# Retimed projection schedule of a decoder-layer kernel: order of the first key and query slots, lags of the high and low splits, and order of the weight pieces

A Trainium2 kernel in raw Bass, reviewed for correctness before it was run.

## The reference

~~~python
import numpy as np
import jax
import jax.numpy as jnp
def _softmax(x, axis=-1):
    return jax.nn.softmax(x, axis=axis)
def _gelu(x):
    return jax.nn.gelu(x, approximate=True)
def _silu(x):
    return jax.nn.silu(x)
def _sigmoid(x):
    return jax.nn.sigmoid(x)
def _layernorm(x, axis=-1, eps=1e-05):
    m = jnp.mean(x, axis=axis, keepdims=True)
    v = jnp.var(x, axis=axis, keepdims=True)
    return (x - m) / jnp.sqrt(v + eps)
def _scatter_add(tgt, idx, src, axis=0):
    return tgt.at[idx].add(src)
def _segment_sum(src, seg, n):
    return jax.ops.segment_sum(src, seg, n)
kernel_name = 'mk_decoder_postln_d1_seqx_r8_d68129'
def setup_inputs(seed: int=0):
    np.random.seed(seed)
    _w = jnp.asarray
    def _rec_inputs():
        import jax
        import jax.numpy as jnp
        _rk = jax.random.key(seed)
        x = 7.22e-05 + 1 * jax.random.normal(jax.random.fold_in(_rk, 1), (4, 256, 256), jnp.float32)
        _lenS = 256 - jax.random.randint(jax.random.fold_in(_rk, 7), (4,), 0, max(1, 256 // 4) + 1, jnp.int32)
        _lenS2 = 256 - jax.random.randint(jax.random.fold_in(_rk, 8), (4,), 0, max(1, 256 // 4) + 1, jnp.int32)
        _ctx_1024P = jax.random.normal(jax.random.fold_in(_rk, 11), (4, 16, 128), jnp.float32)
        _ctx_1024c = jax.random.dirichlet(jax.random.fold_in(_rk, 511), 0.3 * jnp.ones((16,), jnp.float32), (4, 256))
        _ctx_1024t = jnp.einsum('bsk,bkd->bsd', _ctx_1024c, _ctx_1024P)
        _ctx_1024t = _ctx_1024t * jax.lax.rsqrt(jnp.mean(jnp.square(_ctx_1024t)) + 1e-12) * 0.953939
        ctx_1024 = 2.81802e-05 + 1.00001 * (_ctx_1024t + 0.3 * jax.random.normal(jax.random.fold_in(_rk, 611), (4, 256, 128), jnp.float32))
        return (x, ctx_1024)
    x, ctx_1024 = _rec_inputs()
    def _L0_attn_setup():
        import jax, jax.numpy as jnp
        import numpy as np
        B, T, C = (1, 512, 256)
        H, HK, D = (16, 4, 128)
        W = 128
        THETA = 10000.0
        def sine_table(features, length, max_timescale):
            fraction = jnp.arange(0, features, 2, dtype=jnp.float32) / features
            timescale = max_timescale ** fraction
            ang = jnp.arange(length, dtype=jnp.float32)[:, None] / timescale[None, :]
            ang = jnp.concatenate([ang, ang], axis=-1)
            return (jnp.sin(ang), jnp.cos(ang))
        def rotate_half(x):
            x1, x2 = jnp.split(x, 2, axis=-1)
            return jnp.concatenate([-x2, x1], axis=-1)
        def apply_rope(u, sin, cos):
            return u * cos[None, :, None, :] + rotate_half(u) * sin[None, :, None, :]
        key = jax.random.key(seed)
        ks = jax.random.split(key, 5)
        std = 0.02
        return {'x': jax.random.normal(ks[0], (B, T, C), jnp.float32), 'q_kernel': jax.random.normal(ks[1], (C, H * D), jnp.float32) * std, 'k_kernel': jax.random.normal(ks[2], (C, HK * D), jnp.float32) * std, 'v_kernel': jax.random.normal(ks[3], (C, HK * D), jnp.float32) * std, 'out_kernel': jax.random.normal(ks[4], (H * D, C), jnp.float32) * std}
    _L0_attn_all = _L0_attn_setup()
    _L0_attn_in = {k: v for k, v in _L0_attn_all.items() if k in ('q_kernel', 'k_kernel', 'v_kernel', 'out_kernel')}
    del _L0_attn_all
    def _L0_xattn_setup():
        import jax, jax.numpy as jnp
        import numpy as np
        key = jax.random.key(seed)
        ks = jax.random.split(key, 6)
        B, L, N, C, D = (8, 64, 256, 128, 128)
        return {'teacher_logits': jax.random.normal(ks[0], (B, L, N), dtype=jnp.float32), 'teacher_features': jax.random.normal(ks[1], (B, N, C), dtype=jnp.float32), 'Wq': jax.random.normal(ks[2], (D, C), dtype=jnp.float32) * (1.0 / np.sqrt(C)), 'bq': jnp.zeros((D,), dtype=jnp.float32), 'Wk': jax.random.normal(ks[3], (D, C), dtype=jnp.float32) * (1.0 / np.sqrt(C)), 'bk': jnp.zeros((D,), dtype=jnp.float32)}
    _L0_xattn_all = _L0_xattn_setup()
    _L0_xattn_in = {k: v for k, v in _L0_xattn_all.items() if k in ('Wq', 'bq', 'Wk', 'bk')}
    del _L0_xattn_all
    def _L0_ffn_setup():
        import jax, jax.numpy as jnp
        import numpy as np
        D_MODEL, D_FF, NS, NR, KR = (256, 176, 2, 16, 4)
        B, S = (4, 256)
        def _moe_forward(u, shared_w1, shared_b1, shared_w2, shared_b2, routed_w1, routed_b1, routed_w2, routed_b2, centroids, bias):
            b, s, d = u.shape
            flat = u.reshape(-1, d)
            T = flat.shape[0]
            h = jax.nn.relu(jnp.einsum('td,ndf->ntf', flat, shared_w1) + shared_b1[:, None, :])
            shared_out = jnp.einsum('ntf,nfd->td', h, shared_w2) + shared_b2.sum(0)
            out = flat + shared_out
            scores = jax.nn.sigmoid(flat @ centroids.T) + bias
            vals, idx = jax.lax.top_k(scores, KR)
            gating = jnp.zeros_like(scores).at[jnp.arange(T)[:, None], idx].set(vals)
            gating = gating / jnp.clip(gating.sum(-1, keepdims=True), 1e-08)
            def step(acc, ew):
                w1, b1, w2, b2, g = ew
                hj = jax.nn.relu(flat @ w1 + b1)
                yj = hj @ w2 + b2
                return (acc + yj * g[:, None], None)
            rout0 = jnp.zeros_like(flat)
            rout, _ = jax.lax.scan(step, rout0, (routed_w1, routed_b1, routed_w2, routed_b2, gating.T))
            return (out + rout).reshape(b, s, d)
        key = jax.random.key(seed)
        ks = jax.random.split(key, 10)
        s1 = 1.0 / np.sqrt(D_MODEL)
        s2 = 1.0 / np.sqrt(D_FF)
        return {'u': jax.random.normal(ks[0], (B, S, D_MODEL), dtype=jnp.float32), 'shared_w1': jax.random.normal(ks[1], (NS, D_MODEL, D_FF), dtype=jnp.float32) * s1, 'shared_b1': jnp.zeros((NS, D_FF), dtype=jnp.float32), 'shared_w2': jax.random.normal(ks[2], (NS, D_FF, D_MODEL), dtype=jnp.float32) * s2, 'shared_b2': jnp.zeros((NS, D_MODEL), dtype=jnp.float32), 'routed_w1': jax.random.normal(ks[3], (NR, D_MODEL, D_FF), dtype=jnp.float32) * s1, 'routed_b1': jnp.zeros((NR, D_FF), dtype=jnp.float32), 'routed_w2': jax.random.normal(ks[4], (NR, D_FF, D_MODEL), dtype=jnp.float32) * s2, 'routed_b2': jnp.zeros((NR, D_MODEL), dtype=jnp.float32), 'centroids': jax.random.normal(ks[5], (NR, D_MODEL), dtype=jnp.float32) * s1, 'bias': jnp.zeros((NR,), dtype=jnp.float32)}
    _L0_ffn_all = _L0_ffn_setup()
    _L0_ffn_in = {k: v for k, v in _L0_ffn_all.items() if k in ('shared_w1', 'shared_b1', 'shared_w2', 'shared_b2', 'routed_w1', 'routed_b1', 'routed_w2', 'routed_b2', 'centroids', 'bias')}
    del _L0_ffn_all
    return {'x': x, 'ctx_1024': ctx_1024, 'L0_attn_q_kernel': _L0_attn_in['q_kernel'], 'L0_attn_k_kernel': _L0_attn_in['k_kernel'], 'L0_attn_v_kernel': _L0_attn_in['v_kernel'], 'L0_attn_out_kernel': _L0_attn_in['out_kernel'], 'L0_xattn_Wq': _L0_xattn_in['Wq'], 'L0_xattn_bq': _L0_xattn_in['bq'], 'L0_xattn_Wk': _L0_xattn_in['Wk'], 'L0_xattn_bk': _L0_xattn_in['bk'], 'L0_ffn_shared_w1': _L0_ffn_in['shared_w1'], 'L0_ffn_shared_b1': _L0_ffn_in['shared_b1'], 'L0_ffn_shared_w2': _L0_ffn_in['shared_w2'], 'L0_ffn_shared_b2': _L0_ffn_in['shared_b2'], 'L0_ffn_routed_w1': _L0_ffn_in['routed_w1'], 'L0_ffn_routed_b1': _L0_ffn_in['routed_b1'], 'L0_ffn_routed_w2': _L0_ffn_in['routed_w2'], 'L0_ffn_routed_b2': _L0_ffn_in['routed_b2'], 'L0_ffn_centroids': _L0_ffn_in['centroids'], 'L0_ffn_bias': _L0_ffn_in['bias']}
def reference(x, ctx_1024, L0_attn_q_kernel, L0_attn_k_kernel, L0_attn_v_kernel, L0_attn_out_kernel, L0_xattn_Wq, L0_xattn_bq, L0_xattn_Wk, L0_xattn_bk, L0_ffn_shared_w1, L0_ffn_shared_b1, L0_ffn_shared_w2, L0_ffn_shared_b2, L0_ffn_routed_w1, L0_ffn_routed_b1, L0_ffn_routed_w2, L0_ffn_routed_b2, L0_ffn_centroids, L0_ffn_bias):
    import jax
    import jax.numpy as jnp
    def _L0_attn_ref(x, q_kernel, k_kernel, v_kernel, out_kernel):
        import jax, jax.numpy as jnp
        import numpy as np
        B, T, C = (1, 512, 256)
        H, HK, D = (16, 4, 128)
        W = 128
        THETA = 10000.0
        def sine_table(features, length, max_timescale):
            fraction = jnp.arange(0, features, 2, dtype=jnp.float32) / features
            timescale = max_timescale ** fraction
            ang = jnp.arange(length, dtype=jnp.float32)[:, None] / timescale[None, :]
            ang = jnp.concatenate([ang, ang], axis=-1)
            return (jnp.sin(ang), jnp.cos(ang))
        def rotate_half(x):
            x1, x2 = jnp.split(x, 2, axis=-1)
            return jnp.concatenate([-x2, x1], axis=-1)
        def apply_rope(u, sin, cos):
            return u * cos[None, :, None, :] + rotate_half(u) * sin[None, :, None, :]
        b, t, c = x.shape
        q = jnp.dot(x, q_kernel).reshape(b, t, H, D)
        k = jnp.dot(x, k_kernel).reshape(b, t, HK, D)
        v = jnp.dot(x, v_kernel).reshape(b, t, HK, D)
        sin, cos = sine_table(D, t, THETA)
        q = apply_rope(q, sin, cos)
        k = apply_rope(k, sin, cos)
        rep = H // HK
        k = jnp.repeat(k, rep, axis=2)
        v = jnp.repeat(v, rep, axis=2)
        nb = t // W
        qb = q.reshape(b, nb, W, H, D)
        kb = k.reshape(b, nb, W, H, D)
        vb = v.reshape(b, nb, W, H, D)
        pad = ((0, 0), (1, 0), (0, 0), (0, 0), (0, 0))
        kp = jnp.pad(kb, pad)
        vp = jnp.pad(vb, pad)
        kw = jnp.concatenate([kp[:, :-1], kp[:, 1:]], axis=2)
        vw = jnp.concatenate([vp[:, :-1], vp[:, 1:]], axis=2)
        scale = 1.0 / np.sqrt(D)
        scores = jnp.einsum('bnqhd,bnkhd->bnhqk', qb, kw).astype(jnp.float32) * scale
        p = jnp.arange(W)[:, None]
        j = jnp.arange(2 * W)[None, :]
        base = (j >= p) & (j <= p + W)
        blk = jnp.arange(nb)[:, None, None]
        mask = base[None] & ((blk > 0) | (j[None] >= W))
        scores = jnp.where(mask[None, :, None], scores, jnp.float32(-1e+30))
        probs = jax.nn.softmax(scores, axis=-1).astype(v.dtype)
        ob = jnp.einsum('bnhqk,bnkhd->bnqhd', probs, vw)
        out = ob.reshape(b, t, H * D)
        return jnp.dot(out, out_kernel)
    def _L0_xattn_ref(teacher_logits, teacher_features, Wq, bq, Wk, bk):
        import jax, jax.numpy as jnp
        import numpy as np
        query = jnp.einsum('bnc,dc->bnd', teacher_features, Wq) + bq
        key = jnp.einsum('bnc,dc->bnd', teacher_features, Wk) + bk
        energy = jnp.einsum('bnd,bmd->bnm', query, key)
        attention = jax.nn.softmax(energy, axis=-1)
        x_m = jnp.einsum('bln,bmn->blm', teacher_logits, attention)
        return x_m
    def _L0_ffn_ref(u, shared_w1, shared_b1, shared_w2, shared_b2, routed_w1, routed_b1, routed_w2, routed_b2, centroids, bias):
        import jax, jax.numpy as jnp
        import numpy as np
        D_MODEL, D_FF, NS, NR, KR = (256, 176, 2, 16, 4)
        B, S = (4, 256)
        def _moe_forward(u, shared_w1, shared_b1, shared_w2, shared_b2, routed_w1, routed_b1, routed_w2, routed_b2, centroids, bias):
            b, s, d = u.shape
            flat = u.reshape(-1, d)
            T = flat.shape[0]
            h = jax.nn.relu(jnp.einsum('td,ndf->ntf', flat, shared_w1) + shared_b1[:, None, :])
            shared_out = jnp.einsum('ntf,nfd->td', h, shared_w2) + shared_b2.sum(0)
            out = flat + shared_out
            scores = jax.nn.sigmoid(flat @ centroids.T) + bias
            vals, idx = jax.lax.top_k(scores, KR)
            gating = jnp.zeros_like(scores).at[jnp.arange(T)[:, None], idx].set(vals)
            gating = gating / jnp.clip(gating.sum(-1, keepdims=True), 1e-08)
            def step(acc, ew):
                w1, b1, w2, b2, g = ew
                hj = jax.nn.relu(flat @ w1 + b1)
                yj = hj @ w2 + b2
                return (acc + yj * g[:, None], None)
            rout0 = jnp.zeros_like(flat)
            rout, _ = jax.lax.scan(step, rout0, (routed_w1, routed_b1, routed_w2, routed_b2, gating.T))
            return (out + rout).reshape(b, s, d)
        return _moe_forward(u, shared_w1, shared_b1, shared_w2, shared_b2, routed_w1, routed_b1, routed_w2, routed_b2, centroids, bias)
    x = _layernorm(x + _L0_attn_ref(x, L0_attn_q_kernel, L0_attn_k_kernel, L0_attn_v_kernel, L0_attn_out_kernel), axis=-1)
    x = _layernorm(x + _L0_xattn_ref(x, ctx_1024, L0_xattn_Wq, L0_xattn_bq, L0_xattn_Wk, L0_xattn_bk), axis=-1)
    x = _layernorm(x + _L0_ffn_ref(x, L0_ffn_shared_w1, L0_ffn_shared_b1, L0_ffn_shared_w2, L0_ffn_shared_b2, L0_ffn_routed_w1, L0_ffn_routed_b1, L0_ffn_routed_w2, L0_ffn_routed_b2, L0_ffn_centroids, L0_ffn_bias), axis=-1)
    return x
_drawn_inputs = setup_inputs
def setup_inputs(seed=0):
    import zlib
    import numpy as np
    out = dict(_drawn_inputs(seed))
    spreads = {'L0_xattn_bq': (0.0, 0.1),
     'L0_xattn_bk': (0.0, 0.8),
     'L0_ffn_shared_b1': (0.0, 0.1),
     'L0_ffn_shared_b2': (0.0, 0.1),
     'L0_ffn_routed_b1': (0.0, 0.542),
     'L0_ffn_routed_b2': (0.0, 0.368),
     'L0_ffn_bias': (0.0, 0.1)}
    factors = {'L0_attn_q_kernel': 4.944, 'L0_attn_k_kernel': 5.504}
    for name, (base, spread) in spreads.items():
        noise = np.random.default_rng([zlib.crc32(name.encode()), seed]).standard_normal(out[name].shape)
        drawn = base * np.exp(spread * noise) if base else spread * noise
        out[name] = jnp.asarray(drawn.astype(out[name].dtype))
    for name, factor in factors.items():
        out[name] = (out[name] * factor).astype(out[name].dtype)
    return out
~~~

## The kernel before

This version passed the check below.

Parts that the change does not touch are left out, as marked.

~~~python
from contextlib import ExitStack
import itertools
import numpy as np
import concourse.bass as bass
from concourse import mybir
F32 = mybir.dt.float32
F32R = mybir.dt.float32r
ALU = mybir.AluOpType
ACT = mybir.ActivationFunctionType
AX = mybir.AxisListType
P = 128
B, T, C = 4, 256, 256
KC = C // P
TT = T // P
NT = B * TT
H, HK, D = 16, 4, 128
G = H // HK
W = 128
SCALE = float(1.0 / np.sqrt(D))
MASKED = -1e30
CX = 128
CROSS = 2 * D + 64
NS, NR, KR, FF = 2, 16, 4, 176
NE = NS + NR
F = NE * FF
NC = -(-F // P)
LAST = F - (NC - 1) * P
UNGATED = NS * FF // P
TOP = NC - 1
UP_COLS = LAST + NR
DOWN_ROWS = LAST + NR + NS
NI = 2 * NC
AFTER = 3
EPS = 1e-5
THETA = 10000.0
N = B * T
HALF = 512
NEVER = -3e38
FAR = 3e38
I32 = mybir.dt.int32
RSQRT_BITS = 0x5F3759DF
NEWTON = 3
NEWTON_STEPS = 2 + 3 * NEWTON
SLOT_AT = {"q0": -1.5, "k0": -1.25, "q1": -0.75, "q2": -0.5, "q3": 1.75,
           "k1": 2.75, "q4": 4.75, "v1": 5.5, "v0": 6.5, "q5": 7.25, "q6": 7.75, "q7": 11,
           "n": 25.5, "m0": 26.5, "m1": 26.75, "y": 29.35}
WINDOW = -2.5
def in_window(at):
    w = int((at - WINDOW) // H)
    return w, at - H * w
SLOTS = sorted(SLOT_AT, key=lambda s: in_window(SLOT_AT[s])[1])
NSLOT = len(SLOTS)
LATE = [s for s in SLOTS if in_window(SLOT_AT[s])[0] == 1]
FILLS = [(turn, s) for turn in range(B + 1) for s in SLOTS if (turn if s in LATE else turn < B)]
ROPES = [s for s in SLOTS if s[0] in "kq"]
NROPE = len(ROPES)
HALVED = [s for s in ROPES if s != "q7"]
SPLITS = [s for s in SLOTS if s[0] == "v"]
NSPLIT = len(SPLITS)
LAST_M = [s for s in SLOTS if s[0] == "m"][-1]
LAST_V = [s for s in SLOTS if s[0] == "v"][-1]
RING = 2
AHEAD = RING
WORK_AT = {
    "pe": {"score": 0, "slot": 0, "turn": 3, "values0": 7.25, "values1": 9, "out0": 9.25,
           "out1": 11},
    "act": {"next x": 11.6, "slot": 0, "high": 1.2, "exp": 0.74, "probs_hi": 3, "heads_hi0": 7.25, "heads_hi1": 9.25,
            "normed 1": 25.2, "normed 2": 28.95},
    "dve": {"slot": 0, "top": -0.5, "recip": 0.74, "probs_lo": 3, "heads_lo0": 7.25, "heads_lo1": 9,
            "residual": 22.75, "moments 1": 23, "moments 2": 26.75},
    "pool": {"next x": 11.7, "slot": 0, "low": 0.35, "normalise": 0.5, "norm 1": 22.75, "norm 2": 26.75, "keep": 28.75},
}
LATER = {"act": {"y": -0.05}, "dve": {"n": -0.5, "m0": -0.75, "m1": -0.25, "y": -0.25}}
PIECE_NAMES = ["q0", "k", "q1", "q2", "v", "q3", "o0", "o1", "o2", "o3"]
PIECE_AT = dict(zip(PIECE_NAMES, (-2.1, -2.05, -2.0, 2.2, 2.3, 5.4, 6.6, 8.1, 10.1, 12.1)))
ONCE_AT = {
    "pe": {"cross 0": -2.6, "cross 1": -2.4, "energy 0": -2.3, "energy 1": -2.25,
           "attT 0": 1.1, "energy 2": 2.2, "attT 1": 2.6, "energy 3": 3.3, "attT 2": 6.0, "attT 3": 6.9},
    "act": {"cross 0": -2.6, "x": -2.5, "cross 1": -2.4, "e_exp 0": -0.98, "e_exp 1": -0.4, "attT 0": 1.3,
            "attT 1": 2.75, "e_exp 2": 3.1, "e_exp 3": 4.1, "attT 2": 6.2, "attT 3": 7.1},
    "dve": {"cross 0": -2.6, "cross 1": -2.4, "e_top 0": -1.3, "e_top 1": -0.9, "e_rsum 0": -0.85, "e_rsum 1": 0.55,
            "e_top 2": 2.6, "e_rsum 2": 3.3, "e_top 3": 3.55, "e_rsum 3": 4.3},
    "pool": {"x": -2.45, "e_norm 0": -0.85, "e_norm 1": 0.6, "e_norm 2": 3.3, "e_norm 3": 4.4},
}
def window_order(engine):
    events = []
    for work, lag in WORK_AT[engine].items():
        if work in ("high", "low"):
            events += [(SLOT_AT[s] + lag, work, s) for s in HALVED]
        elif work == "slot":
            events += [(SLOT_AT[s] + lag + LATER.get(engine, {}).get(s, 0), work, s) for s in SLOTS if engine != "pool" or s in ROPES]
        elif work in ("residual", "keep") or " " in work:
            events.append((lag, work, 0))
        elif work[-1] in "01":
            events += [(G * g + lag, work, g) for g in range(HK)]
        else:
            events += [(h + lag, work, h) for h in range(H)]
    turns = [(in_window(at)[1], in_window(at)[0], work, of) for at, work, of in events]
    assert all(window in (0, 1) for _, window, _, _ in turns), engine
    turns += [(at, "once", name, 0) for name, at in ONCE_AT[engine].items()]
    if engine in ("act", "dve"):
        turns += [(PIECE_AT[name], "once", "piece", PIECE_NAMES.index(name)) for name in PIECE_NAMES]
    return [(window, work, of) for _, window, work, of in sorted(turns, key=lambda e: e[0])]
def take_turn(engine, b, windows, doers):
    for window, work, of in window_order(engine):
        if window not in windows:
            continue
        if window == "once":
            doers["once"](work, of)
        else:
            doers[work](b - window, of)
def slot_count(b, s):
    turn = b + (s in LATE)
    if isinstance(turn, int):
        return FILLS.index((turn, s)) + 1
    return NSLOT * turn - len(LATE) + SLOTS.index(s) + 1
def freed_count(b, s):
    turn, n = b + (s in LATE), SLOTS.index(s)
    if isinstance(turn, int):
        before = [i for i, (_, other) in enumerate(FILLS[:slot_count(b, s) - 1]) if (n - SLOTS.index(other)) % 2 == 0]
        return before[-1] + 1 if before else 0
    return NSLOT * turn - len(LATE) + n - 1
def rope_count(b, s):
    return NROPE * b + ROPES.index(s) + 1
def halved_count(b, s):
    return len(HALVED) * b + HALVED.index(s) + 1
def split_count(b, s):
    return NSPLIT * b + SPLITS.index(s) + 1
def head_count(b, h):
    return H * b + h + 1 + AHEAD
def place(engine, name):
    return ORDER[engine].index(name) + 1
def pv_count(b, g, blk):
    return 2 * HK * b + 2 * g + blk + 2
def half_of(i):
    return divmod(i, NC)
def rows_of(i):
    return LAST if i % NC == TOP else P
def up_cols(c):
    return UP_COLS if c == TOP else P
def down_rows(c):
    return DOWN_ROWS if c == TOP else P
def is_top(i):
    return i % NC == TOP
def nth_up(i):
    return i - i // NC
def step_of(u):
    return u + u // (NC - 1)
NU = 2 * (NC - 1)
def split_place(c):
    return 1 if c == TOP else c + 2
def gate_count(i):
    h, c = half_of(i)
    return h * (NC - UNGATED) + c - UNGATED + 1
def gate_parts(i):
    c = i % NC
    parts, row, end = [], max(c * P, NS * FF), c * P + rows_of(i)
    while row < end:
        expert = row // FF
        stop = min(end, (expert + 1) * FF)
        parts.append((expert - NS, row - c * P, stop - c * P))
        row = stop
    return parts
def down_count(i):
    return i + 1 - (i >= NC)
NORM_TILES = ((0, 4), (4, 6), (6, 7), (7, 8))
NORM_ORDER = [("stats", 0), ("var", 0), ("shift", 0), ("stats", 1), ("var", 1), ("stats", 2), ("shift", 1),
              ("var", 2), ("stats", 3), ("var", 3), ("shift", 2), ("shift", 3)]
STORED_BY_ACT = 6
BY_DVE = (0, 1, 7)
BY_ACT = (2, 3, 4, 5, 6)
def final_count(work, g):
    count = 0
    for w, n in NORM_ORDER:
        a, z = NORM_TILES[n]
        count += {"stats": z - a, "var": z - a, "shift": 2 if n < len(NORM_TILES) - 1 else 1}[w]
        if (w, n) == (work, g):
            return count
def gates_loaded(i):
    return 16 * sum(len(gate_parts(j)) for j in range(i % 3, i + 1, 3) if j % NC >= UNGATED)
def rope_tables():
    fraction = np.arange(0, D, 2, dtype=np.float32) / np.float32(D)
    timescale = np.float32(THETA) ** fraction
    angle = np.arange(T, dtype=np.float32)[:, None] / timescale[None, :]
    cos, sin = np.cos(angle).T, np.sin(angle).T
    cos_t = np.concatenate([cos, cos], 0)
    sin_t = np.concatenate([-sin, sin], 0)
    return cos_t, sin_t
def window_mask():
    p, j = np.arange(W)[:, None], np.arange(2 * W)[None, :]
    return np.where((j >= p) & (j <= p + W), np.float32(0), np.float32(MASKED)).astype(np.float32)
def decoder_layer(nc, x, xt, cross_0, cross_1, pieces, w1, w2, small, tables_c, ident_c, out, gates_d):
    es = ExitStack()
    with es:
        def sb(name, shape, dt=F32, where=es):
            return where.enter_context(nc.sbuf_tensor(name, shape, dt))
        def sem(name):
            return es.enter_context(nc.semaphore(name))
        bank = [es.enter_context(nc.psum_tensor(f"bank{i}", [P, HALF], F32)) for i in range(8)]
        proj_bank, score_bank, prob_bank = bank[0:2], bank[2:4], bank[4:6]
        pv_bank, attn_bank = bank[6], bank[7]
        ident = sb("ident", [P, P])
        res = sb("res", [P, NT, C])
        attT = sb("attT", [P, B, KC, T])
        xln = sb("xln", [P, TT, C])
        x1T = sb("x1T", [P, KC, T])
        moments = sb("moments", [P, TT, 2])
        bn = sb("bn", [P, TT, 6])
        var_eps = sb("var_eps", [P, TT])
        negated = sb("negated", [P, 2, TT])
        newton = sb("newton", [P, 3, TT])
        factor = sb("factor", [P, TT])
        unused = sb("unused", [P, 1])
        q_lo = sb("q_lo", [P, 4, 2, W], F32R)
        small_sb = sb("small_sb", [P, NC + NR])
        b1_cols, gbias_sb = small_sb[:, 0:NC], small_sb[:, NC:NC + NR]
        ntop = sb("ntop", [P, 2, 2])
        psums = sb("psums", [P, RING, 2])
        rsums = sb("rsums", [P, RING, 2])
        ln_stats = sb("ln_stats", [P, NT, 6])
        ln_mv = sb("ln_mv", [P, NT, 2])
        ln_eps = sb("ln_eps", [P, 1])
        ln_shift = sb("ln_shift", [P, NT])
        ln_std = sb("ln_std", [P, NT])
        ln_rstd = sb("ln_rstd", [P, NT])
        HT = NT // 2
        SC = NR + 4
        sig = sb("sig", [P, HT, NR])
        choice = sb("choice", [P, HT, SC])
        taken = sb("taken", [P, HT, SC])
        best = sb("best", [P, HT, 8])
        chosen = sb("chosen", [P, HT, NR])
        gate_sum = sb("gate_sum", [P, HT])
        gate_rsum = sb("gate_rsum", [P, HT])
        gates = sb("gates", [P, 2, LAST + HT * (NR + NS)])
        att = ExitStack()
        to_256 = sb("to_256", [P, 24])
        stage = sb("stage", [P, 4, 1024], F32, att)
        wq_hi = sb("wq_hi", [P, KC, H * D], F32R, att)
        wq_lo = sb("wq_lo", [P, KC, H * D], F32R, att)
        wk_hi = sb("wk_hi", [P, KC, HK * D], F32R, att)
        wk_lo = sb("wk_lo", [P, KC, HK * D], F32R, att)
        wv_hi = sb("wv_hi", [P, KC, HK * D], F32R, att)
        wv_lo = sb("wv_lo", [P, KC, HK * D], F32R, att)
        xraw = sb("xraw", [P, KC, T], F32, att)
        xT_hi = sb("xT_hi", [P, KC, T], F32R, att)
        xT_lo = sb("xT_lo", [P, KC, T], F32R, att)
        tables = sb("tables", [P, 2 * HALF], F32, att)
        cos_t, sin_t, mask = tables[:, 0:T], tables[:, T:2 * T], tables[:, 2 * T:2 * T + 2 * W]
        swapped = sb("swapped", [P, 2, HALF], F32, att)
        by_cos = sb("by_cos", [P, 2, HALF], F32, att)
        q_hi = sb("q_hi", [P, 4, 2, W], F32R, att)
        by_sin = swapped
        queryT = sb("queryT", [P, 4, 2, T], F32, att)
        keyT = sb("keyT", [P, HK, T], F32, att)
        scores = sb("scores", [P, 2, 3 * W], F32, att)
        probs = sb("probs", [P, RING, 3 * W], F32, att)
        nprobs = sb("nprobs", [P, RING, 3 * W], F32, att)
        v_hi = sb("v_hi", [P, TT, HK * D], F32R, att)
        v_lo = sb("v_lo", [P, TT, HK * D], F32R, att)
        pT_hi = sb("pT_hi", [P, 2, 3, G, W], F32R, att)
        pT_lo = sb("pT_lo", [P, 2, 3, G, W], F32R, att)
        oT_hi = sb("oT_hi", [P, 2, HALF], F32R, att)
        oT_lo = sb("oT_lo", [P, 2, HALF], F32R, att)
        cross = ExitStack()
        cross_sb = sb("cross_sb", [P, CROSS + N], F32, cross)
        xwT = cross_sb[:, 0:2 * D].rearrange("p (a d) -> p a d", a=2)
        xb_cols, ctxT = cross_sb[:, 2 * D:2 * D + 2], cross_sb[:, CROSS:CROSS + N]
        xqT = sb("xqT", [P, N], F32, cross)
        xkT = sb("xkT", [P, N], F32, cross)
        e_ntop = sb("e_ntop", [P, B, 2], F32, cross)
        e_exp = sb("e_exp", [P, B, 2, T], F32, cross)
        e_sum = sb("e_sum", [P, B, 2], F32, cross)
        e_rsum = sb("e_rsum", [P, B, 2], F32, cross)
        cross.close()
# ... lines 276 to 290 left out
        EARLY = 9
# ... lines 292 to 302 left out
        GATE_ROWS = slice(LAST, LAST + NR + NS)
# ... lines 304 to 320 left out
        e_normed = sem("e_normed")
        pe, act, dve = sem("pe_step"), sem("act_step"), sem("dve_step")
        gates_out, ld_gates = sem("gates_out"), [sem(f"ld_gates{r}") for r in range(3)]
        top_up_done, logits_out, top_relu_done = sem("top_up_done"), sem("logits_out"), sem("top_relu_done")
# ... lines 325 to 343 left out
        PIECES = [by_name[name] for name in PIECE_NAMES]
        def piece_low(e, name):
            e.wait_ge(w_lo, PIECE_NAMES.index(name) + 1)
        def stage_view(n):
            return stage[:, n % 4, :].rearrange("p (k n) -> p k n", k=PIECES[n][2])
# ... lines 349 to 365 left out
        W_CHUNKS = ((0, UNGATED), (UNGATED, 8), (8, 16), (16, TOP), (TOP, NC))
# ... lines 367 to 372 left out
        Y_PLACE = [(6, 0), (6, 1), (7, 0), (7, 1), (0, 0), (0, 1), (1, 0), (5, 0)]
# ... lines 374 to 387 left out
        E_BANK = [6, 7, 6, 7]
# ... lines 389 to 391 left out
        def _(sp):
# ... lines 393 to 401 left out
            for n in range(4, len(PIECES)):
                piece_low(sp, PIECE_NAMES[n - 4])
                sp.dma_start(stage[:, n % 4, :], pieces[n]).then_inc(ld_stage[n % 4], 16)
            sp.dma_start(res[:], x_tiles).then_inc(ld_res, 16)
# ... lines 406 to 455 left out
        def _(e):
# ... lines 457 to 524 left out
            def down_tiles(i, tiles):
# ... lines 526 to 533 left out
                return mm
            def slot(b, s):
                n, kind, j = SLOTS.index(s), s[0], int(s[1:] or 0)
                o = proj_bank[n % 2]
# ... lines 538 to 591 left out
            def values(b, g, blk):
                e.wait_ge(pT_done, head_count(b, G * g + G - 1))
                e.wait_ge(emptied, slot_count(b, LAST_V))
                if isinstance(b, int) and b == 0 and g == 0 and blk == 0:
                    after("act", "attT 2")
                if not is_last(b, g, blk):
                    e.wait_ge(oT_done, pv_count(b, g, blk) - 1)
# ... lines 599 to 607 left out
            def project_out(b, g, blk):
                if isinstance(b, int) and b == 0 and g == 0 and blk == 0:
                    after("act", "attT 3")
                if g == 0 and blk == 0:
                    e.wait_ge(res_done, b + 1)
# ... lines 613 to 627 left out
            def after(engine, name):
                e.wait_ge({'act': act, 'dve': dve}[engine], place(engine, name))
            def once(work, of):
                if work[:-2] == "cross":
# ... lines 632 to 639 left out
                elif work[:-2] == "energy":
                    c = int(work[-1])
                    after("act", f"xqT {c // 2}"), after("dve", f"xkT {c // 2}")
                    if c < 2:
                        after("dve", f"xkT {c}")
                    else:
                        after("act", f"attT {c - 2}")
                    for t in range(TT):
                        r = slice(c * T + t * P, c * T + (t + 1) * P)
# ... lines 649 to 651 left out
                else:
# ... lines 653 to 660 left out
                    step(mm, work)
            doers = {"slot": slot, "score": score, "turn": turn, "once": once,
                     "values0": lambda b, g: values(b, g, 0), "values1": lambda b, g: values(b, g, 1),
                     "out0": lambda b, g: project_out(b, g, 0), "out1": lambda b, g: project_out(b, g, 1)}
            e.wait_ge(idle_set, 1)
            keep_busy(1)
            take_turn("pe", 0, (0, "once"), doers)
            piece_low(e, "o3")
            with e.Fori(1, B) as b:
                take_turn("pe", b, (0, 1), doers)
# ... lines 671 to 693 left out
            for i in range(NI - 3):
# ... lines 695 to 697 left out
                if i == 2:
                    e.wait_ge(top_relu_done, 1)
                    e.wait_ge(gatesT_done, 1)
                    slot(z, "n")
                if i == 4:
                    slot(z, "m0")
                    slot(z, "m1")
                if i == 8:
                    slot(z, "y")
                if i == 10:
                    up_top(1)
# ... lines 709 to 716 left out
        def _(e):
# ... lines 718 to 769 left out
            def split_x(b):
                e.wait_ge(ld_xt, 16 * (b + 1))
                nc.scalar.copy(xT_hi[:], xraw[:]).then_inc(x_hi_done, 1)
            def slot(b, s):
                n, kind, j = SLOTS.index(s), s[0], int(s[1:] or 0)
                if kind in "nm":
# ... lines 776 to 785 left out
                else:
# ... lines 787 to 791 left out
                    nc.scalar.copy(swapped[half:D, r % 2, :], o[0:half, :]).then_inc(swap_done, 1)
            def high(b, s):
                if isinstance(b, int) and b == 0:
                    return
# ... lines 796 to 811 left out
            def normed(b, which):
# ... lines 813 to 818 left out
                ins.then_inc(ln_done, 1)
            def probs_hi(b, h):
                e.wait_ge(turned, head_count(b, h))
                nc.scalar.copy(pT_hi[:, (h // G) % 2, :, h % G, :],
# ... lines 823 to 827 left out
            def step(ins, name):
                assert ORDER["act"][n[0]] == name, (ORDER["act"][n[0]], name)
                n[0] += 1
                ins.then_inc(act, 1)
            def after(name):
                e.wait_ge(pe, place("pe", name))
# ... lines 834 to 860 left out
            e.sem_inc(high_done, len(HALVED))
            doers = {"next x": lambda b, _: split_x(b + 1), "slot": slot, "high": high, "exp": softmax_exp, "probs_hi": probs_hi, "once": once,
                     "heads_hi0": lambda b, g: heads_hi(b, g, 0), "heads_hi1": lambda b, g: heads_hi(b, g, 1),
                     "normed 1": lambda b, _: normed(b, 0), "normed 2": lambda b, _: normed(b, 1)}
            take_turn("act", 0, (0, "once"), doers)
            with e.Fori(1, B - 1) as b:
                take_turn("act", b, (0, 1), doers)
            take_turn("act", B - 1, (0, 1), dict(doers, **{"next x": lambda b, _: None}))
            z = B - 1
            split(TOP)
            softmax_exp(z, 13)
            softmax_exp(z, 14)
            probs_hi(z, 11)
            e.wait_ge(ld_small, 16)
            top_out(0)
            probs_hi(z, 12)
            softmax_exp(z, 15)
            heads_hi(z, 2, 0)
            score_exp(0)
            split(0)
            probs_hi(z, 13)
            probs_hi(z, 14)
            heads_hi(z, 2, 1)
            split(1)
            probs_hi(z, 15)
            relu(0)
            split(2)
# ... lines 888 to 894 left out
            for u in range(2, NU):
# ... lines 896 to 907 left out
                if i == 11:
                    slot(z, "y")
                if i == 13:
                    top_out(1)
# ... lines 912 to 930 left out
        def _(e):
            low = lambda o, full, hi: nc.vector.tensor_tensor(o, full, hi.bitcast(F32), ALU.subtract)
            def piece(n):
                e.wait_ge(w_hi, n + 1)
                low(PIECES[n][1], stage_view(n), PIECES[n][0]).then_inc(w_lo, 1)
            def gate(i):
                if i % NC < UNGATED:
# ... lines 938 to 946 left out
            def hid_low(i):
                n = down_rows(i % NC)
                e.wait_ge(hid_hi_done, i + 1)
                low(hid_lo[0:n, i % 3, :], hid_of(i), hid_hi[0:n, i % 3, :]).then_inc(hid_done, 1)
            def twice(h, u):
                e.wait_ge(y_done, down_count(NC * h + u))
# ... lines 953 to 1002 left out
            def copy_gates(h):
# ... lines 1004 to 1006 left out
                nc.vector.tensor_copy(top_hid[h][GATE_ROWS, :], gates_bank[GATE_ROWS, :]).then_inc(gatesT_done, 1)
            def slot(b, s):
                n, kind, j = SLOTS.index(s), s[0], int(s[1:] or 0)
                o = proj_bank[n % 2]
                if kind == "y":
                    e.wait_ge(x2_hi_done, b + 1)
                    tokens = bass.ds(b * T, T)
                    low(x2T_lo[:, :, tokens], o[:].rearrange("p (k t) -> p k t", k=KC), x2T_hi[:, :, tokens]).then_inc(emptied, 1)
                    return
                if kind == "n":
# ... lines 1017 to 1023 left out
                if kind == "v":
                    e.wait_ge(split_hi, split_count(b, s))
                    low(v_lo[:, j, :], o[:], v_hi[:, j, :]).then_inc(emptied, 1)
                    return
                r = ROPES.index(s)
# ... lines 1029 to 1051 left out
            def probs_lo(b, h):
                e.wait_ge(pT_hi_done, head_count(b, h))
                g = (h // G) % 2
                low(pT_lo[:, g, :, h % G, :], prob_bank[h % 2][:, 0:3 * W].rearrange("p (k q) -> p k q", k=3),
                    pT_hi[:, g, :, h % G, :]).then_inc(pT_done, 1)
            def heads_lo(b, g, blk):
                e.wait_ge(oT_hi_done, pv_count(b, g, blk))
                low(oT_lo[:, blk, :], pv_of(b, g, blk)[:], oT_hi[:, blk, :]).then_inc(oT_done, 1)
            def residual(b, _):
                e.wait_ge(attn_done, b + 1)
# ... lines 1062 to 1095 left out
            def after_act(name):
                e.wait_ge(act, place("act", name))
            def once(work, of):
                if work == "piece":
# ... lines 1100 to 1116 left out
            for s in (oT_done, res_done):
                e.sem_inc(s, 1)
            doers = {"slot": slot, "top": mask_and_top, "recip": recip, "probs_lo": probs_lo, "once": once,
                     "heads_lo0": lambda b, g: heads_lo(b, g, 0), "heads_lo1": lambda b, g: heads_lo(b, g, 1),
                     "residual": residual, "moments 1": lambda b, _: moments_of(b, 0),
# ... lines 1122 to 1189 left out
            for u in range(2, NU):
# ... lines 1191 to 1200 left out
                if i == 5:
                    slot(z, "n")
                if i == 7:
                    slot(z, "m0")
                    slot(z, "m1")
                    moments_of(z, 1)
                if i == 11:
                    slot(z, "y")
                if i == 15:
                    sigmoid(1)
# ... lines 1211 to 1237 left out
        def _(e):
            def slot(b, s):
                if s[0] not in "kq":
                    return
# ... lines 1242 to 1246 left out
            def low_parts(b, s):
# ... lines 1248 to 1255 left out
                ins.then_inc(low_done, 1)
            def normalise(b, h):
                u = h % RING
                e.wait_ge(rsum_done, head_count(b, h))
# ... lines 1260 to 1272 left out
            def split_low(c):
                up_low(c)
                down_low(c)
            def keep(b, _):
                e.wait_ge(ln_done, 2 * b + 2)
                e.sem_inc(pool_passed, 1)
# ... lines 1279 to 1314 left out
            e.sem_inc(low_done, len(HALVED))
            doers = {"next x": lambda b, _: x_low(b + 1), "once": once, "slot": slot, "low": low_parts, "normalise": normalise, "keep": keep, "norm 1": lambda b, _: layer_norm(b, 0),
                     "norm 2": lambda b, _: layer_norm(b, 1)}
            take_turn("pool", 0, (0, "once"), doers)
            with e.Fori(1, B - 1) as b:
                take_turn("pool", b, (0, 1), doers)
            take_turn("pool", B - 1, (0, 1), dict(doers, **{"next x": lambda b, _: None}))
            z = B - 1
            up_low(TOP)
            normalise(z, 13)
            normalise(z, 14)
            normalise(z, 15)
            down_low(TOP)
            for c in range(6):
# ... lines 1329 to 1333 left out
            for c in range(11, 13):
                split_low(c)
            keep(z, 0)
            for c in range(13, TOP):
                split_low(c)
def once_order(engine, steps):
    return [n for w in sorted(ONCE_AT[engine], key=ONCE_AT[engine].get) for n in steps.get(w, [w])]
ORDER = {
    "pe": once_order("pe", {f"cross {h}": [f"xp {a} {h}" for a in range(2)] for h in range(2)}),
    "act": once_order("act", {"x": [], **{f"cross {h}": [f"xqT {h}"] for h in range(2)}}),
    "dve": once_order("dve", {f"cross {h}": [f"xkT {h}"] for h in range(2)}),
}
def laid_out(inputs):
# ... lines 1347 to 1364 left out
    pieces = np.stack([w.reshape(-1, P, w.shape[1]).transpose(1, 0, 2).reshape(P, -1)
                       for w in (rows_of_piece[name] for name in PIECE_NAMES)])
    return {"x": x, "xt": xt, "cross_0": cross_0, "cross_1": ctx_t[:, HALF:], "pieces": pieces, "w1": w1, "w2": w2, "small": small,
            "tables_c": np.concatenate([cos_c, sin_c, window_mask()], 1), "ident_c": np.eye(P, dtype=np.float32)}
def kernel(**inputs):
# ... lines 1370 to 1373 left out
    for name, a in laid_out(inputs).items():
        a = np.ascontiguousarray(a)
        arrays[f"in_{name}"] = a
        args.append(nc.dram_tensor(f"in_{name}", a.shape, mybir.dt.from_np(a.dtype), kind="ExternalInput").ap())
    out = nc.dram_tensor("out", (B, T, C), F32, kind="ExternalOutput").ap()
    gates_d = nc.dram_tensor("gates_d", (2, NR, HALF), F32, kind="Internal").ap()
# ... lines 1380 to 1383 left out
~~~

## The change

The change moves the first key projection ahead of the first query projection in each batch turn, so that the rotated keys and their split halves are ready sooner for the first score. To match, the key weights become the first staged piece. The high split on the Scalar engine and the low split on GpSimd get nearly equal lags, so that GpSimd no longer sits waiting for a split that comes later on the other engine. The arithmetic is meant to stay the same.

~~~diff
--- before.py
+++ after.py
@@ -40,9 +40,9 @@
 I32 = mybir.dt.int32
 RSQRT_BITS = 0x5F3759DF
 NEWTON = 3
 NEWTON_STEPS = 2 + 3 * NEWTON
-SLOT_AT = {"q0": -1.5, "k0": -1.25, "q1": -0.75, "q2": -0.5, "q3": 1.75,
+SLOT_AT = {"q0": -1.7, "k0": -2.2, "q1": -0.75, "q2": -0.5, "q3": 1.75,
            "k1": 2.75, "q4": 4.75, "v1": 5.5, "v0": 6.5, "q5": 7.25, "q6": 7.75, "q7": 11,
            "n": 25.5, "m0": 26.5, "m1": 26.75, "y": 29.35}
 WINDOW = -2.5
 def in_window(at):
@@ -63,17 +63,17 @@
 AHEAD = RING
 WORK_AT = {
     "pe": {"score": 0, "slot": 0, "turn": 3, "values0": 7.25, "values1": 9, "out0": 9.25,
            "out1": 11},
-    "act": {"next x": 11.6, "slot": 0, "high": 1.2, "exp": 0.74, "probs_hi": 3, "heads_hi0": 7.25, "heads_hi1": 9.25,
+    "act": {"next x": 11.6, "slot": 0, "high": 1.1, "exp": 0.74, "probs_hi": 3, "heads_hi0": 7.25, "heads_hi1": 9.25,
             "normed 1": 25.2, "normed 2": 28.95},
     "dve": {"slot": 0, "top": -0.5, "recip": 0.74, "probs_lo": 3, "heads_lo0": 7.25, "heads_lo1": 9,
             "residual": 22.75, "moments 1": 23, "moments 2": 26.75},
-    "pool": {"next x": 11.7, "slot": 0, "low": 0.35, "normalise": 0.5, "norm 1": 22.75, "norm 2": 26.75, "keep": 28.75},
+    "pool": {"next x": 11.7, "slot": 0, "low": 1.2, "normalise": 0.5, "norm 1": 22.75, "norm 2": 26.75, "keep": 28.75},
 }
 LATER = {"act": {"y": -0.05}, "dve": {"n": -0.5, "m0": -0.75, "m1": -0.25, "y": -0.25}}
-PIECE_NAMES = ["q0", "k", "q1", "q2", "v", "q3", "o0", "o1", "o2", "o3"]
-PIECE_AT = dict(zip(PIECE_NAMES, (-2.1, -2.05, -2.0, 2.2, 2.3, 5.4, 6.6, 8.1, 10.1, 12.1)))
+PIECE_NAMES = ["k", "q0", "q1", "q2", "v", "q3", "o0", "o1", "o2", "o3"]
+PIECE_AT = dict(zip(PIECE_NAMES, (-2.38, -2.36, -2.34, 2.2, 2.3, 5.4, 6.6, 8.1, 10.1, 12.1)))
 ONCE_AT = {
     "pe": {"cross 0": -2.6, "cross 1": -2.4, "energy 0": -2.3, "energy 1": -2.25,
            "attT 0": 1.1, "energy 2": 2.2, "attT 1": 2.6, "energy 3": 3.3, "attT 2": 6.0, "attT 3": 6.9},
     "act": {"cross 0": -2.6, "x": -2.5, "cross 1": -2.4, "e_exp 0": -0.98, "e_exp 1": -0.4, "attT 0": 1.3,
~~~

## The check

The check is the build for the chip, then a run in the instruction-level simulator with its race detector on. The run must end, and the outputs must be finite and agree with the reference within bounds. The ways it can end:

A. it passes
B. a data race: two accesses to the same memory (SBUF, PSUM or DRAM) that nothing orders, a PSUM bank conflict among them
C. a semaphore race: a wait that different increments can meet, or an increment or clear that is not ordered with a wait and can change what the wait sees
D. deadlock or hang: instructions wait on each other for ever, whether the build finds the cycle, the simulator stops, or the run times out
E. NaN or inf turns up in an output or on the way
F. wrong values: finite, but they differ from the reference by more than the check allows
G. a read of memory that was never written or still holds another tile's data, or an access out of bounds
H. the build refuses the kernel: no space, an operand or instruction that the hardware rules do not allow, or a check of the builder such as low-precision accumulation
I. the chip stops the program with an error

## The review, before the run

Only the per-engine orders and the counts derived from `SLOTS`, `ROPES`, `HALVED` and `PIECE_NAMES` change. Each engine runs in order, so the faults to look for are cyclic waits and orderings that used to hold by accident.

**New order.** `SLOTS` becomes k0, q0, q1, q2, q3, k1, q4, v1, v0, q5, q6, n, m0, m1, q7, y. Only the first two swap. k0 takes `proj_bank[0]` and q0 takes `proj_bank[1]`. `NROPE` is 10, so the `r % 2` buffers still alternate across turns.

**Projection bank 0, turn 1.** `freed_count` with a loop variable gives 16·1 − 4 + 0 − 1 = 11 for k0. Turn 0 has 12 fills, and the twelfth, q7, sits in the same bank. The count is therefore one short.
- Previously score 14 of the old batch ran first on PE and needed the rotated q7. Now k0 at −2.2 precedes score 14 at −2.
- Another edge covers it. "out0" of group 1 (13.25) consumes `oT_done` from "heads_lo0" of group 1 (11.25). DVE runs that after its q7 slot (11).
- Scalar reads q7 at 11, before "next x" at 11.6. GpSimd forms the low x at 11.7, after its own q7 slot.
- From turn 2 on the formula lands on q7 exactly.

**Deadlock over score 0.** GpSimd's `normalise` 15 needs "recip" 15 on DVE (−0.26). DVE runs that after "top" 0 (−0.5), which needs score 0, which needs the low halves of q0 and k0.
- GpSimd has low k0 at −1.0.
- Low q0 is at −1.7 + 1.2, exactly −0.5 in doubles, which ties with `normalise` 15 at 15.5 − 16.
- `sorted(turns, key=lambda e: e[0])` is stable, and "low" precedes "normalise" in `WORK_AT["pool"]`, so low q0 goes first. There is no cycle, but there is no margin either.
- Later lows fit: q1 0.45 before `normalise` 1 at 1.5; q2 0.7 before 3.5; q3 2.95 before 5.5; q4 5.95 and k1 3.95 before 7.5; q5 8.45 before 9.5; q6 8.95 before 11.5.
- Scalar does high k0 at −1.1 and high q0 at −0.6. Both precede `probs_hi` 13 (0), whose turn follows score 0 on PE.

**k0 ahead of score 14.** DVE runs "top" 14 (−2.5) before slot k0 (−2.2), while PE issues k0 before score 14. PE does not wait for k0 to be emptied before score 14, so both proceed. q1 reuses bank 0 only after DVE's k0 slot.

**Reused operands.** k0 rewrites key heads 0 and 1, last read by score 7. Scores 14 and 15 read head 3. `q_hi` and `q_lo` entries 0 to 2 were last read by scores 8 to 13, all before k0 on PE. `high` still returns on batch 0, and nothing new touches the closed `cross` region then.

**Pieces.** `PIECES`, the stacked input, the staging index and `piece_low` all derive from `PIECE_NAMES`. Piece times rise monotonically, and all three stay after "cross 1" (−2.4) on Scalar and DVE, so their relative order there is unchanged. Each staging reload waits for the piece four earlier.

**First turn.** Energies 0 and 1 still precede both slots. `e_top` 0 moves behind slot k0 on DVE, and neither early slot needs it. `ORDER` comes from `ONCE_AT`, which is unchanged.

**Tail and numerics.** Late fills keep their indices and parity. The same products are summed, so values should not move.

**Least trusted place.** The omitted bodies of the PE `slot` and `score`, and of the DVE `slot`. A wait for x or for the tables tied to "q0" would leave k0 unordered. A score 0 waiting only on k0, formerly the later of the pair, would miss q0. The visible counting is generic over names, which argues against both.

Chances: A 0.71, B 0.12, C 0.02, D 0.08, E 0.01, F 0.02, G 0.02, H 0.01, I 0.01.

Forecast: A

## The result

The version passed the check.

## An earlier try

An earlier version of this change deadlocked:

~~~text
DeadlockException: Deadlock detected!
simulate(): machine quiescent with 32 timeline(s) still parked — deadlock:
  core 0 I-2587: parked on SemWait { wait: SyncWait { sync_type: semaphore, id: 112, ant_name: Some("projected"), wait_mode: sem_ge_imm, wait_value: Some(1), wait_reg: None }, receive_overhead_ns: 8 }
  core 0 I-2588: parked on DeviceAcquire { device: Engine { engine: Activation, component: WAIT_STAGE }, role: OTHER, parts: DeviceParts { mask: 65535, mode: 0 } }
  core 0 I-2590: parked on DeviceAcquire { device: Engine { engine: Activation, component: WAIT_STAGE }, role: OTHER, parts: DeviceParts { mask: 65535, mode: 0 } }
  core 0 I-2592: parked on DeviceAcquire { device: Engine { engine: Activation, component: WAIT_STAGE }, role: OTHER, parts: DeviceParts { mask: 65535, mode: 0 } }
  core 0 I-2594: parked on DeviceAcquire { device: Engine { engine: Activation, component: WAIT_STAGE }, role: OTHER, parts: DeviceParts { mask: 65535, mode: 0 } }
  core 0 I-2596: parked on DeviceAcquire { device: Engine { engine: Activation, component: WAIT_STAGE }, role: OTHER, parts: DeviceParts { mask: 65535, mode: 0 } }
[cut]
~~~

From that version to this one:

~~~diff
--- before.py
+++ after.py
@@ -66,19 +66,19 @@
            "out1": 11},
     "act": {"next x": 11.6, "slot": 0, "high": 1.1, "exp": 0.74, "probs_hi": 3, "heads_hi0": 7.25, "heads_hi1": 9.25,
             "normed 1": 25.2, "normed 2": 28.95},
     "dve": {"slot": 0, "top": -0.5, "recip": 0.74, "probs_lo": 3, "heads_lo0": 7.25, "heads_lo1": 9,
             "residual": 22.75, "moments 1": 23, "moments 2": 26.75},
     "pool": {"next x": 11.7, "slot": 0, "low": 1.2, "normalise": 0.5, "norm 1": 22.75, "norm 2": 26.75, "keep": 28.75},
 }
 LATER = {"act": {"y": -0.05}, "dve": {"n": -0.5, "m0": -0.75, "m1": -0.25, "y": -0.25}}
 PIECE_NAMES = ["k", "q0", "q1", "q2", "v", "q3", "o0", "o1", "o2", "o3"]
-PIECE_AT = dict(zip(PIECE_NAMES, (-2.1, -2.05, -2.0, 2.2, 2.3, 5.4, 6.6, 8.1, 10.1, 12.1)))
+PIECE_AT = dict(zip(PIECE_NAMES, (-2.38, -2.36, -2.34, 2.2, 2.3, 5.4, 6.6, 8.1, 10.1, 12.1)))
 ONCE_AT = {
     "pe": {"cross 0": -2.6, "cross 1": -2.4, "energy 0": -2.3, "energy 1": -2.25,
            "attT 0": 1.1, "energy 2": 2.2, "attT 1": 2.6, "energy 3": 3.3, "attT 2": 6.0, "attT 3": 6.9},
     "act": {"cross 0": -2.6, "x": -2.5, "cross 1": -2.4, "e_exp 0": -0.98, "e_exp 1": -0.4, "attT 0": 1.3,
             "attT 1": 2.75, "e_exp 2": 3.1, "e_exp 3": 4.1, "attT 2": 6.2, "attT 3": 7.1},
     "dve": {"cross 0": -2.6, "cross 1": -2.4, "e_top 0": -1.3, "e_top 1": -0.9, "e_rsum 0": -0.85, "e_rsum 1": 0.55,
             "e_top 2": 2.6, "e_rsum 2": 3.3, "e_top 3": 3.55, "e_rsum 3": 4.3},
     "pool": {"x": -2.45, "e_norm 0": -0.85, "e_norm 1": 0.6, "e_norm 2": 3.3, "e_norm 3": 4.4},
 }
~~~

## Which parts matter

Each of these was run through the same check:

- the change without its part at lines 44 to 44 (from `SLOT_AT = {"q0": -1.5, "k0": -1.25, "q1": -0.75, "q2": -0.5, "q3": 1.7`) of the kernel before: deadlocked ("DeadlockException: Deadlock detected! / simulate(): machine quiescent with 12 timeline(s) still parked — deadlock: /   core 0 I-2831: parked on SemWait { wait: SyncWait { sync_type: semaphore, id: 125, ant_name: Some("turned"), wait_mode: sem_ge_reg, wait_value: None, wait_reg: Some("Activation_tmp_2761") }, receive_overhead_ns: 8 }")
- the change without its part at lines 67 to 67 (from `"act": {"next x": 11.6, "slot": 0, "high": 1.2, "exp": 0.74, "probs_hi`) of the kernel before: passed the check
- the change without its part at lines 71 to 75 (from `"pool": {"next x": 11.7, "slot": 0, "low": 0.35, "normalise": 0.5, "no`) of the kernel before: deadlocked ("DeadlockException: Deadlock detected! / simulate(): machine quiescent with 32 timeline(s) still parked — deadlock: /   core 0 I-2587: parked on SemWait { wait: SyncWait { sync_type: semaphore, id: 112, ant_name: Some("projected"), wait_mode: sem_ge_imm, wait_value: Some(1), wait_reg: None }, receive_overhead_ns: 8 }")

## Why

The pass rests on relative order inside each engine's instruction list. `window_order` sorts on the time alone, and each engine then waits in that order. Two orders carry the change; the earlier try bears on the first and the run without the line 44 part on the second.

**Weight pieces before the first slot.** The first fill is now k0, so `slot_count(0, "k0")` is 1. On Scalar and Vector, "once" work and slots share one list. With `PIECE_AT` starting at -2.38, piece "k" stands before slot k0 at -2.2.

The earlier try had the pieces at -2.1, -2.05 and -2.0, and it deadlocked with Scalar parked on `projected` at value 1. In Scalar's code order slot k0 (-2.2) is the waiter, and piece "k" (-2.1) stands behind it. The Vector half of a piece waits on it with `e.wait_ge(w_hi, n + 1)` and only then raises `w_lo`. The PE fill that would raise `projected` must need that low half. That wait, and Scalar's `w_hi` increment, are in lines left out, so these two links are inferred. From that try to the passing version only `PIECE_AT` changed.

The run that restored old lines 71 to 75 parked at the same wait. It also restored the old low lag and piece order, so it isolates less.

**Low split of q0 before `normalise` 15.** In the loop, work of the previous batch (window 1) is mixed with work of the new one:
- On GpSimd, low q0 falls at -1.7 + 1.2 = -0.5, and `normalise` 15 at 15.5 - 16 = -0.5.
- The sort is stable and "low" precedes "normalise" in `WORK_AT["pool"]`, so low q0 comes first.
- On Vector, "top" 0 (-0.5) precedes "recip" 15 (-0.26).
- On PE, score 0 and turn 13 both fall at 0, and "score" is listed before "turn".

Without the line 44 part, q0 stays at -1.5 and k0 at -1.25, while the lag of 1.2 remains. Their lows then fall at -0.3 and -0.05, behind `normalise` 15. That `normalise` waits for "recip" 15, which stands behind "top" 0, which needs score 0, which needs the lows. Turn 13 stands behind score 0 on PE, so Scalar's `probs_hi` 13 at 0 waits on `turned`.

The run parked Scalar on `turned` with a register-held value, which fits. The log names neither the head nor the trip, and the waits of "top" 0 and score 0 are in lines left out. A slightly larger low lag with the new slots would reverse the order and should close the same cycle (not run).

**Projection bank 0.** For trip b = 1, `freed_count` gives 16 - 4 + 0 - 1 = 11 for k0, but q7 is the twelfth fill of turn 0 and used the same bank. Visible lines close the gap for Vector's read, and the same chain should for Scalar's:
- On PE, values1 of group 1 (13) waits `oT_done` for `pv_count(b, g, blk) - 1`, which is 4 in batch 0.
- `oT_done` starts at 1, so the third `heads_lo` supplies 4. Vector runs it at 11.25, after its q7 slot at 11.
- That `heads_lo` waits on `oT_hi_done`, which Scalar's `heads_hi0` at 11.25 should raise (its body is left out), also after Scalar's q7 slot.

Both readers of q7's bank are thus done before k0. From b = 2 the count is 27, which is q7 itself.

**What was not needed.** Restoring Scalar's "high" lag to 1.2 also passed, so the 1.1 is not needed for correctness. Whether the swap of piece names is needed by itself, and what a low lag of 0.35 does with the new slots and pieces, are not run.

## On a chip

No chip run is shown. The Trainium skill's PSUM page says the hardware neither arbitrates nor stalls a collision on one bank and quadrant but raises an error, so k0's refill of bank 0 in trip b = 1, whose own count is one short, depends on a chip on indirect orderings such as the `oT_done` chain in the code.

## The review in hindsight

The forecast was right. One step it rested on was the tie of "low" q0 with `normalise` 15: "There is no cycle, but there is no margin either." The run without the line 44 part fits the cycle described there.

The real gap is in the pieces. The review wrote "all three stay after "cross 1" (−2.4) on Scalar and DVE, so their relative order there is unchanged" and compared them with each other and with that work, not with the slots. The order that mattered is piece "k" at -2.38 against slot k0 at -2.2 on the same engines, where the earlier try deadlocked. `PIECE_AT` and `SLOT_AT` show it directly.

For bank 0 the review leaned on "out0", whose wait on `oT_done` is not among the printed lines. The printed wait on `oT_done` in `values` already gives the edge to Vector's read.

## What to carry to other kernels

When work is moved earlier in a static per-engine order, list what it consumes and check that every producer still stands ahead of it in each engine's list, including one-time work such as weight splits. Then fold the previous iteration's work into the same order and follow each wait round to its own engine; the three deadlocked runs shown fit lists left in the wrong relative order. Treat equal times as an order fixed by the sort's tie rule, and compute them exactly.
